# A change to a kernel

A Trainium2 kernel in raw Bass. Each change is traced through the code before it is run; then its result is given, and at the end why.

## The inputs

From the reference program:

~~~python
kernel_name = 'mk_conv_preact_d2_conv_nchw256_r4_2b1e96'
~~~

The reference program's inputs, by name, type and shape:

~~~text
x: float32 [32, 64, 56, 56]
L0_conv_dw_weight: float32 [64, 1, 3, 3]
L0_conv_prelu1_a: float32 [64]
L0_conv_bn1_gamma: float32 [64]
L0_conv_bn1_beta: float32 [64]
L0_conv_bn1_mean: float32 [64]
L0_conv_bn1_var: float32 [64]
L0_conv_pw_weight: float32 [64, 64]
L0_conv_prelu2_a: float32 [64]
L0_conv_bn2_gamma: float32 [64]
L0_conv_bn2_beta: float32 [64]
L0_conv_bn2_mean: float32 [64]
L0_conv_bn2_var: float32 [64]
L1_conv_W: float32 [576, 64]
L1_conv_b: float32 [576]
~~~

## The kernel

This version passes the check below. Parts that the changes do not touch are left out, as marked.

~~~python
from contextlib import ExitStack
import concourse.bass as bass
from concourse import mybir
F32 = mybir.dt.float32
BF16 = mybir.dt.bfloat16
FP16 = mybir.dt.float16
U32 = mybir.dt.uint32
ALU = mybir.AluOpType
ACT = mybir.ActivationFunctionType
AX = mybir.AxisListType
P = 128
RING = 4
X_RING = 3
EPS = 1e-5
def preact_involution_kernel(nc, x, dw, a1, gam1, bet1, mu1, var1, pw, a2, gam2, bet2, mu2, var2, W, b, out):
    B, C, H, WD = x.shape
    KK = 9
    NPIX = H * WD
    TILES = B * C // P
    ROWS = 7
    CH = ROWS * WD
    CHUNKS = H // ROWS
    QUARTERS = CHUNKS // 2
    QP = 2 * CH
    QR = 2 * ROWS
    HP, WP = H + 2, WD + 2
    UNITS = QUARTERS * KK
    SLOTS = 4
    JOBS = CHUNKS // 2
    N_GROUP = 2 * NPIX
    BUFS = 3
    PLANES = 9
    PAIR_K = KK - 1
    assert P == 2 * C and CH <= 512
    x_t = x.rearrange("(n s) c h w -> n (s c) (h w)", s=2)
    out_t = out.rearrange("(n s) c h w -> n (s c) (h w)", s=2)
    with ExitStack() as ctx:
        def sb(name, shape, dt):
            return ctx.enter_context(nc.sbuf_tensor(name, shape, dt))
        def sem(name):
            return ctx.enter_context(nc.semaphore(name))
        xb = sb("xb", [P, X_RING, NPIX], F32)
        signs = sb("signs", [P, 2, HP, WP], BF16)
        q = sb("q", [P, 2, HP, WP], F32)
        mirror = sb("mirror", [P, 2, QUARTERS, ROWS, WP], F32)
        unused = sb("unused", [P, NPIX], BF16)
        ab = sb("ab", [P, 2, 2, 2, CH], BF16)
        prod = sb("prod", [P, BUFS, PLANES, QP], F32)
        ob = sb("ob", [P, QUARTERS, QP], F32)
        st = sb("st", [P, RING, 34], F32)
        prm_rows = sb("prm_rows", [10, P], F32)
        prm = sb("prm", [P, 10], F32)
        ident = sb("ident", [P, P], FP16)
        ident_bf = sb("ident_bf", [P, P], BF16)
        pw_k = sb("pw_k", [P, P], BF16)
        dw_diag = sb("dw_diag", [P, KK, P], BF16)
        pw_block = sb("pw_block", [P, P], BF16)
        pw_a = sb("pw_a", [P, P], BF16)
        pw_b = sb("pw_b", [P, P], BF16)
        ident_sg = sb("ident_sg", [P, P], BF16)
        pw_a_sg = sb("pw_a_sg", [P, P], BF16)
        pw_b_sg = sb("pw_b_sg", [P, P], BF16)
        ident_f32 = sb("ident_f32", [P, P], F32)
        w_t = sb("w_t", [P, KK, C], F32)
        bias = sb("bias", [P, KK], F32)
        col = sb("col", [P, 30], F32)
        minus_half = sb("minus_half", [P, 2], F32)
        minus_k_terms = sb("minus_k_terms", [P, 1], BF16)
        dws = sb("dws", [P, KK], F32)
        RAW = KK * C + C + 2 * KK
        raw = prod[:, 0, 0, 0:RAW]
        LARGE = KK * C + KK
        w_raw, b_raw = raw[:, 0:KK * C], raw[:, KK * C:LARGE]
        pw_raw, dw_raw = raw[:, LARGE:LARGE + C], raw[:, LARGE + C:LARGE + C + KK]
        centred = prod[:, 1, 0:4, :].rearrange("p k n -> p (k n)")
        tap_ps = ctx.enter_context(nc.psum_tensor("tap_ps", [P, SLOTS, 2, 512], F32))
        A1, GAM1, BET1, MU1, VAR1, A2, GAM2, BET2, MU2, VAR2 = range(10)
        (RS1, RS2,
         S1, SA, T1, S2, T2,
         SG, NTAU, A_SC, B_SC, A_BI, B_BI,
         HALF_T0, NEG_HALF_T0, KEEP_A, KEEP_B, STEP_A, STEP_B, W_A, W_B,
         TMP, VE1, VE2,
         SGD, NEG_D, S2_SG, NEG_K, NEG_DK, Z_BI) = range(30)
        SUM0, SH0, NM0, SQ0, SHV0, VAR0, R0, ZS, ZB, INVZ, RATIO, NEG_ZS, HALF_B = range(13)
        SUM1, SH1, NM1, SQ1, SHV1, VARIANCE1, QS, QB, B4, QS_ZS, MEAN1, CEN1, SUM0_B = range(13, 26)
        PART0, ROOT0, INV0, FIX0, PART1, ROOT1, INV1, FIX1 = range(26, 34)
        sums = sb("sums", [P, 2, JOBS], F32)
        scaled = sb("scaled", [P, JOBS], F32)
        squares = sb("squares", [P, JOBS], F32)
        scaled_squares = sb("scaled_squares", [P, JOBS], F32)
        def c_(n):
            return col[:, n:n + 1]
        def two(n):
            return col[:, n:n + 2]
        def p_(n):
            return prm[:, n:n + 1]
        signed_in, rows_in, w_in, prm_turned = sem("signed_in"), sem("rows_in"), sem("w_in"), sem("prm_turned")
        ident_ready, ident32_ready, pads_ready, half_ready = sem("ident_ready"), sem("ident32_ready"), sem("pads_ready"), sem("half_ready")
        rows_too, diag_ready = sem("rows_too"), sem("diag_ready")
        squared = sem("squared")
        x_first, sum0_half, signs_part = sem("x_first"), sem("sum0_half"), sem("signs_part")
        pool_set, dve_set, act_set = sem("pool_set"), sem("dve_set"), sem("act_set")
        var_eps_ready, rs_ready, signs_ready, signs_set = sem("var_eps_ready"), sem("rs_ready"), sem("signs_ready"), sem("signs_set")
        bias_ready, w_turned, pw_turned, k_ready, pwk_ready = sem("bias_ready"), sem("w_turned"), sem("pw_turned"), sem("k_ready"), sem("pwk_ready")
        consts_ready, w_copied = sem("consts_ready"), sem("w_copied")
        x_loaded = [sem(f"x_loaded{i}") for i in range(X_RING)]
        sum0_done, nm0_done, sq0_done, r0_done = sem("sum0_done"), sem("nm0_done"), sem("sq0_done"), sem("r0_done")
        signs_done, inv_z_done, ratio_done = sem("signs_done"), sem("inv_z_done"), sem("ratio_done")
        sum1_done, nm1_done, sq1_done, r1_done = sem("sum1_done"), sem("nm1_done"), sem("sq1_done"), sem("r1_done")
        shuffled = [sem(f"shuffled_{name}") for name in ("mean0", "var0", "mean1", "var1")]
        root0_step, root1_step, root0_done, root1_done = sem("root0_step"), sem("root1_step"), sem("root0_done"), sem("root1_done")
        inv0_done, inv1_done, fix0_step, fix1_step = sem("inv0_done"), sem("inv1_done"), sem("fix0_step"), sem("fix1_step")
        r0_step, r1_step = sem("r0_step"), sem("r1_step")
        last_summed, last_added = sem("last_summed"), sem("last_added")
        q_done, b4_done = sem("q_done"), sem("b4_done")
        mirrored = [sem("mirrored0"), sem("mirrored1")]
        dw_ready, ab_done, pw_ready, relu_done, h_ready, x1_done = (
            sem("dw_ready"), sem("ab_done"), sem("pw_ready"), sem("relu_done"), sem("h_ready"), sem("x1_done"))
        taps_ready, prod_done = sem("taps_ready"), sem("prod_done")
        summed67, summed_wide, summed35, summed = sem("summed67"), sem("summed_wide"), sem("summed35"), sem("summed")
        folded, paired = [sem(f"folded{i}") for i in range(BUFS)], sem("paired")
        mean_added, banks_added = sem("mean_added"), sem("banks_added")
        stored = [sem("stored0"), sem("stored1")]
        def wait(eng, s, value):
            if value > 0:
                eng.wait_ge(s, value)
        class Tile:
            def __init__(self, n):
                self.n, self.slot, self.x_slot, self.par = n, n % RING, n % X_RING, n % 2
                self.first, self.last = n == 0, n == TILES - 1
            def count(self, per, plus=0):
                return self.n * per + plus
            def rounds(self, per=16):
                return (self.n // X_RING + 1) * per
        def tiles(place, g, delay=0):
            for n in range(TILES):
                if UNITS * n + EARLY.get(n, {}).get(place, COURSE[place]) + delay == g:
                    yield Tile(n)
        def jobs(g, delay):
            for j in range(JOBS):
                for t in tiles(f"job{j}", g, delay):
                    yield t, j
        def quarters(g, delay):
            qq, rest = divmod(g - delay, KK)
            if not rest and 0 <= qq < TILES * QUARTERS:
                yield Tile(qq // QUARTERS), qq % QUARTERS
        def taps(g):
            if 0 <= g < TILES * UNITS:
                yield Tile(g // UNITS), g % UNITS
        units = range(-2 * UNITS - 4, TILES * UNITS + 2 * UNITS)
        def quarter(t, qq):
            return t.n * QUARTERS + qq
        def dve_sums(t):
            return t.n == 1
        def on_pool(g):
            return g % QUARTERS in POOLED and g < (TILES - 1) * QUARTERS
        def in_fours(g):
            return on_pool(g) and g % QUARTERS in FOURS
        def in_pairs(g):
            return on_pool(g) and g % QUARTERS in PAIRED
        def paired_early(g):
            return sum(is_kept(n) or in_pairs(n) for n in range(g + 1))
        def in_banks(g):
            return g % QUARTERS in (SUMMED if g < (TILES - 1) * QUARTERS else SUMMED_LAST)
        def is_kept(g):
            return not on_pool(g) and not in_banks(g)
        def pooled(g):
            return sum(on_pool(n) for n in range(g + 1))
        def banked(g):
            return sum(in_banks(n) for n in range(g + 1))
        def kept(g):
            return sum(is_kept(n) for n in range(g + 1))
        def with_mean(g):
            return pooled(g) + banked(g)
        def planes(g):
            return [prod[:, g % BUFS, n, :] for n in range(PLANES)]
        def dw_banks(t, j):
            return tap_ps[:, slots["dw", t.count(JOBS, j)][0], :, :]
        def once(place, g):
            return PROLOGUE[place] == g
        def begins(g):
            if once("turn_w", g):
                yield "w", 0
            for t, u in taps(g):
                yield "tap", g
                if t.last and u == min(ADD_TO_LAST):
                    yield "last", 0
            for t, j in jobs(g, 0):
                yield "dw", t.count(JOBS, j)
            for t, j in jobs(g, PW_DELAY):
                yield "job", t.count(JOBS, j)
        def ends(g):
            if once("copy_w", g):
                yield "w", 0
            for t, j in jobs(g, DW_OVER):
                yield "dw", t.count(JOBS, j)
            for t, j in jobs(g, X1_DELAY):
                yield "job", t.count(JOBS, j)
            for t, u in taps(g):
                if u % KK != PAIR_K or on_pool(g // KK):
                    yield "tap", g
            for t, qq in quarters(g, KK):
                if is_kept(quarter(t, qq)):
                    yield "tap", KK * quarter(t, qq) + PAIR_K
            for t, qq in quarters(g, TAKE_DELAY):
                if in_banks(quarter(t, qq)):
                    yield "tap", KK * quarter(t, qq) + PAIR_K
            for t, j in jobs(g, PW_DELAY):
                if t.first and j == 0:
                    yield "constants", 0
        def slots_in_turn():
            over, found = {}, {}
            holder = [None] * (SLOTS - 1) + [("constants", 0)]
            for g in units:
# ... lines 215 to 225 left out
        def rows3(ap):
            return ap.rearrange("p (a b) -> p a b", b=WD)
        def row(eng, n, v, landed=rows_in):
            eng.dma_start(prm_rows[n:n + 1, :].rearrange("o (s c) -> o s c", s=2),
                          v.rearrange("(o c) -> o c", o=1).unsqueeze(1).broadcast_to([1, 2, C])).then_inc(landed, 16)
        block = ctx.enter_context(nc.Block())
        @block.sync
        def _(sp):
            row(sp, 4, var1)
            sp.dma_start(dw_raw, dw.rearrange("c a i j -> c (a i j)").unsqueeze(0).broadcast_to([2, C, KK])).then_inc(signed_in, 16)
            sp.dma_start(pw_raw, pw.unsqueeze(0).broadcast_to([2, C, C])).then_inc(signed_in, 16)
            sp.dma_start(xb[:, 0, 0:NPIX // 2], x_t[0, :, 0:NPIX // 2]).then_inc(x_first, 16)
            sp.dma_start(xb[:, 0, NPIX // 2:NPIX], x_t[0, :, NPIX // 2:NPIX]).then_inc(x_loaded[0], 16)
            sp.dma_start(xb[:, 1, :], x_t[1]).then_inc(x_loaded[1], 16)
            sp.dma_start(w_raw.rearrange("p (k i) -> p k i", k=KK),
                         W.rearrange("(c k) i -> c k i", k=KK).unsqueeze(0).broadcast_to([2, C, KK, C])).then_inc(w_in, 16)
            sp.dma_start(b_raw, b.rearrange("(c k) -> c k", k=KK).unsqueeze(0).broadcast_to([2, C, KK])).then_inc(w_in, 16)
            for n in range(2, X_RING):
                sp.dma_start(xb[:, n, :], x_t[n]).then_inc(x_loaded[n], 16)
            def store(t, qq):
                alone = t.last and qq >= 2
                if not alone and qq % 2 == 0:
                    return
                if t.last and qq == QUARTERS - 1:
                    sp.wait_ge(last_summed, 2)
                else:
                    sp.wait_ge(summed, quarter(t, qq) + 1)
                first = qq if alone else qq - 1
                sp.dma_start(out_t[t.n, :, first * QP:(qq + 1) * QP].rearrange("p (q n) -> p q n", n=QP),
                             ob[:, first:qq + 1, :]).then_inc(stored[qq // 2], 16)
            def mirror_half(t, half):
                wait(sp, q_done, t.count(2, half + 1))
                for side in range(2):
                    own, other = slice(side * C, side * C + C), slice(P - C - side * C, P - side * C)
                    of_quarters = q[other, t.par, 1:1 + H, :].rearrange("p (q s r) w -> p q s r w", s=2, r=ROWS)
                    sp.dma_start(mirror[own, t.par, 2 * half:2 * half + 2, :, :],
                                 of_quarters[:, 2 * half:2 * half + 2, side, :, :]).then_inc(mirrored[half], 16)
            def load(t):
                sp.wait_ge(q_done, t.count(2, 2 - 2 * X_RING))
                sp.dma_start(xb[:, t.x_slot, :], x_t[t.n]).then_inc(x_loaded[t.x_slot], 16)
            for g in units:
                for t, qq in quarters(g, OUT_DELAY + 1):
                    store(t, qq)
                for half in range(2):
                    for t in tiles(f"q{half}", g, 1):
                        if half == 0:
                            wait(sp, taps_ready, t.count(UNITS, -UNITS))
                        mirror_half(t, half)
                for t in tiles("load", g):
                    if t.n >= X_RING:
                        load(t)
            sp.wait_ge(stored[0], 16 * TILES)
            sp.wait_ge(stored[1], 16 * (TILES + 1))
        @block.gpsimd
        def _(pool):
            pool.memset(ident_f32[:], 0.0).then_inc(pool_set, 1)
            pool.memset(ident[:], 0.0).then_inc(pool_set, 1)
            pool.memset(minus_half[:], -0.5).then_inc(pool_set, 1)
            pool.memset(pw_block[:], 0.0).then_inc(half_ready, 1)
            for n, v in ((0, a1), (7, bet2), (8, mu2)):
                row(pool, n, v, rows_too)
            pool.wait_ge(pool_set, 3)
            pool.affine_select(out=ident_f32[:], in_=ident_f32[:], compare_op=ALU.not_equal, fill=1.0, base=0,
                               pattern=[[-1, P]], channel_multiplier=1).then_inc(ident32_ready, 1)
            pool.affine_select(out=ident[:], in_=ident[:], compare_op=ALU.not_equal, fill=1.0, base=0,
                               pattern=[[-1, P]], channel_multiplier=1).then_inc(ident_ready, 1)
            pool.wait_ge(var_eps_ready, 1)
            pool.tensor_tensor(col[:, RS1:RS2 + 1], col[:, VE1:VE2 + 1], minus_half[:], ALU.pow).then_inc(rs_ready, 1)
            def fold(t, qq):
                g = quarter(t, qq)
                wait(pool, prod_done, KK * g + 6)
                pool.dma_start(prod[:, g % BUFS, 3:6, :], prod[:, g % BUFS, 0:3, :], accum_op=ALU.add,
                               max_dma_last_dim=6 * QP).then_inc(folded[g % BUFS], 16)
            def fold_four(t, qq):
                g = quarter(t, qq)
                wait(pool, prod_done, KK * g + 8)
                pool.dma_start(prod[:, g % BUFS, 4:8, :], prod[:, g % BUFS, 0:4, :], accum_op=ALU.add,
                               max_dma_last_dim=8 * QP).then_inc(folded[g % BUFS], 16)
            def add_early(t, qq):
                g = quarter(t, qq)
                pr = planes(g)
                if in_pairs(g):
                    pool.wait_ge(prod_done, KK * g + 8)
                    pool.tensor_tensor(pr[6], pr[6], pr[7], ALU.add).then_inc(summed67, 1)
                if is_kept(g):
                    pool.wait_ge(paired, kept(g))
                    pool.tensor_tensor(pr[6], pr[6], pr[7], ALU.add).then_inc(summed67, 1)
            def add_wide(t, qq):
                g = quarter(t, qq)
                pr = prod[:, g % BUFS, :, :]
                pool.wait_ge(folded[g % BUFS], 16 * (g // BUFS + 1))
                if in_fours(g):
                    pool.tensor_tensor(pr[:, 4:6, :], pr[:, 4:6, :], pr[:, 6:8, :], ALU.add).then_inc(summed_wide, 1)
                elif on_pool(g) and not in_pairs(g):
                    pool.wait_ge(mean_added, with_mean(g))
                    pool.tensor_tensor(pr[:, 3:6, :], pr[:, 3:6, :], pr[:, 6:9, :], ALU.add).then_inc(summed_wide, 1)
                else:
                    if in_banks(g):
                        pool.wait_ge(mean_added, with_mean(g))
                    else:
                        pool.wait_ge(summed67, paired_early(g))
                    pool.tensor_tensor(pr[:, 3:5, :], pr[:, 3:5, :], pr[:, 5:7, :], ALU.add).then_inc(summed_wide, 1)
            def add35(t, qq):
                g = quarter(t, qq)
                pr = planes(g)
                if in_fours(g):
                    pool.wait_ge(summed_wide, g + 1)
                    pool.wait_ge(mean_added, with_mean(g))
                    pool.tensor_tensor(pr[4], pr[4], pr[8], ALU.add).then_inc(summed35, 1)
                elif in_pairs(g):
                    pool.wait_ge(summed_wide, g + 1)
                    pool.wait_ge(mean_added, with_mean(g))
                    pool.tensor_tensor(pr[3], pr[3], pr[8], ALU.add).then_inc(summed35, 1)
                elif on_pool(g):
                    pool.wait_ge(summed_wide, g + 1)
                    pool.tensor_tensor(pr[3], pr[3], pr[5], ALU.add).then_inc(summed35, 1)
            def final(t, qq):
                g = quarter(t, qq)
                pr = planes(g)
                wait(pool, stored[qq // 2], t.count(16))
                if on_pool(g):
                    pool.wait_ge(summed35, pooled(g))
                else:
                    pool.wait_ge(summed_wide, g + 1)
                pool.tensor_tensor(ob[:, qq, :], pr[5] if in_fours(g) else pr[3], pr[4], ALU.add).then_inc(summed, 1)
            for g in units:
                for t, qq in quarters(g, FOLD_DELAY):
                    if not in_fours(quarter(t, qq)) and not (t.last and qq == QUARTERS - 1):
                        fold(t, qq)
                for t, qq in quarters(g, FOLD_FOUR_DELAY):
                    if in_fours(quarter(t, qq)):
                        fold_four(t, qq)
                for what, delay in ((add_early, EARLY_ADD_DELAY), (add_wide, WIDE_ADD_DELAY),
                                    (add35, LATE_ADD_DELAY), (final, OUT_DELAY)):
                    for t, qq in quarters(g, delay):
                        if not (t.last and qq == QUARTERS - 1):
                            what(t, qq)
        @block.tensor
        def _(pe):
            pe.wait_ge(ident32_ready, 1)
            pe.wait_ge(rows_in, 16 * 7)
            pe.wait_ge(rows_too, 16 * 3)
            pe.matmul(tap_ps[:, 0, 0, 0:10], prm_rows[:], ident_f32[0:10, 0:10], start=True, stop=True).then_inc(prm_turned, 1)
            pe.wait_ge(ident_ready, 1)
            pe.wait_ge(signs_ready, 3)
            pe.matmul(tap_ps[:, SLOTS - 1, 0, 0:P], pw_block[:], ident_bf[:], start=True, stop=True)
            pe.matmul(tap_ps[:, SLOTS - 1, 0, P:2 * P], pw_block[:], ident_sg[:], start=True, stop=True).then_inc(pw_turned, 1)
            def wait_slot(kind, number):
                before = slots[kind, number][1]
                if before is None:
                    return
                was, n = before
                if was == "constants":
                    pe.wait_ge(consts_ready, 1)
                elif was == "w":
                    pe.wait_ge(w_copied, 1)
                elif was == "dw":
                    pe.wait_ge(ab_done, n + 1)
                elif was == "job":
                    pe.wait_ge(x1_done, n + 1)
                elif n % KK == PAIR_K and in_banks(n // KK):
                    pe.wait_ge(mean_added, with_mean(n // KK))
                elif n % KK == PAIR_K and is_kept(n // KK):
                    pe.wait_ge(paired, kept(n // KK))
                else:
                    pe.wait_ge(prod_done, n + 1)
            def turn_w():
                pe.wait_ge(w_in, 16 * 2)
                wait_slot("w", 0)
                for k in range(KK):
                    for side in range(2):
                        own = slice(side * C, side * C + C)
                        last = pe.matmul(tap_ps[own, slots["w", 0][0], k // 8, (k % 8) * C:(k % 8) * C + C], w_raw[own, k * C:k * C + C],
                                         ident_f32[own, own], start=True, stop=True)
                last.then_inc(w_turned, 1)
            def unit(t, u):
                qq, k = divmod(u, KK)
                g = t.count(UNITS, u)
                slot = slots["tap", g][0]
                wait_slot("tap", g)
                if g == 0:
                    pe.wait_ge(w_copied, 1)
                for half in range(2):
                    if u == half * UNITS // 2:
                        pe.wait_ge(mirrored[half], t.count(32, 32))
                for out_side in range(2):
                    for side in range(2):
                        own, to = slice(side * C, side * C + C), slice(out_side * C, out_side * C + C)
                        first = (2 * qq + side) * ROWS + 1
                        moving = q[own, t.par, first:first + ROWS, 1:1 + WD] if side == out_side else mirror[own, t.par, qq, :, 1:1 + WD]
                        mm = pe.matmul(rows3(tap_ps[to, slot, side, 0:CH]), w_t[own, k, :], moving, start=True, stop=True)
                mm.then_inc(taps_ready, 1)
            def add_in_banks(t, qq, k):
                g = quarter(t, qq)
                slot = slots["tap", KK * g + PAIR_K][0]
                pe.wait_ge(prod_done, KK * (g + 1))
                for half in range(2):
                    mm = pe.matmul(tap_ps[:, slot, half, 0:CH], ident_f32[:], prod[:, g % BUFS, k, half * CH:half * CH + CH],
                                   start=False, stop=(k == 6), skip_group_check=True)
                if k == 6:
                    mm.then_inc(banks_added, 1)
            def add_to_last(k):
                g = TILES * QUARTERS - 1
                slot = slots["last", 0][0]
                if k == 0:
                    wait_slot("last", 0)
                pe.wait_ge(prod_done, KK * g + k + 1)
                for half in range(2):
                    mm = pe.matmul(tap_ps[:, slot, half, 0:CH], ident_f32[:], prod[:, g % BUFS, k, half * CH:half * CH + CH],
                                   start=(k == 0), stop=(k == PAIR_K - 3))
                if k == PAIR_K - 3:
                    mm.then_inc(last_added, 1)
            def depthwise(t, j, taps):
                if t.n < 2 and taps.start == 0:
                    pe.wait_ge(signs_part, j + 1 if t.first else 5 + j // 2)
                elif j == 0 and taps.start == 0:
                    pe.wait_ge(signs_done, t.count(1, -1))
                banks = dw_banks(t, j)
# ... lines 444 to 456 left out
                    mm.then_inc(dw_ready, 1)
            def pointwise(t, j):
                slot = slots["job", t.count(JOBS, j)][0]
                if t.first and j == 0:
                    pe.wait_ge(pwk_ready, 1)
                    pe.matmul(tap_ps[:, SLOTS - 1, 1, 0:1], pw_k[:], minus_k_terms[:], start=True, stop=True).then_inc(k_ready, 1)
                    pe.wait_ge(consts_ready, 1)
                wait_slot("job", t.count(JOBS, j))
                pe.wait_ge(ab_done, t.count(JOBS, j + 1))
                for n, pw_n in enumerate((pw_a, pw_b)):
                    for chunk in range(2):
                        own = slice(chunk * C, chunk * C + C)
                        for image in range(2):
                            to = slice(image * C, image * C + C)
                            mm = pe.matmul(tap_ps[to, slot, chunk, 0:CH], pw_n[own, own], ab[own, j % 2, n, image, :],
                                           start=(n == 0), stop=(n == 1))
                mm.then_inc(pw_ready, 1)
            def add_h(t, j):
                slot = slots["job", t.count(JOBS, j)][0]
                pe.wait_ge(relu_done, t.count(JOBS, j + 1))
                for n, pw_n in enumerate((pw_a_sg, pw_b_sg)):
                    for chunk in range(2):
                        own = slice(chunk * C, chunk * C + C)
                        for image in range(2):
                            to = slice(image * C, image * C + C)
                            mm = pe.matmul(tap_ps[to, slot, chunk, 0:CH], pw_n[own, own], ab[own, j % 2, n, image, :],
                                           start=False, stop=(n == 1), skip_group_check=True)
                mm.then_inc(h_ready, 1)
            pe.wait_ge(diag_ready, 1)
            for g in units:
                if once("turn_w", g):
                    turn_w()
                for t, u in taps(g):
                    unit(t, u)
                    if t.last and u in ADD_TO_LAST:
                        for k in ADD_TO_LAST[u]:
                            add_to_last(k)
                for k, delay in ((7, BANK_DELAY), (6, BANK_DELAY + 1)):
                    for t, qq in quarters(g, delay):
                        if in_banks(quarter(t, qq)):
                            add_in_banks(t, qq, k)
                for part in range(3):
                    for t, j in jobs(g, part):
                        depthwise(t, j, range(3 * part, 3 * part + 3))
                for t, j in jobs(g, PW_DELAY):
                    pointwise(t, j)
                for t, j in jobs(g, ADD_H_DELAY):
                    add_h(t, j)
        @block.scalar
        def _(act):
            def acts(o, i, f, **kw):
                return nc.scalar.activation(o, i, f, **kw)
            for n, v in ((9, var2), (5, a2), (1, gam1), (3, mu1), (2, bet1), (6, gam2)):
                row(nc.scalar, n, v)
            act.wait_ge(signed_in, 16 * 2)
            act.wait_ge(half_ready, 1)
            acts(dws[:], dw_raw, ACT.Sign).then_inc(act_set, 1)
            acts(pw_block[0:C, 0:C], pw_raw[0:C, :], ACT.Sign)
            acts(pw_block[C:P, C:P], pw_raw[C:P, :], ACT.Sign).then_inc(signs_ready, 1)
            def s_(t, n):
                return st[:, t.slot, n:n + 1]
            junk = [None]
            def junk_free(done, value):
                if junk[0]:
                    act.wait_ge(*junk[0])
                junk[0] = done, value
            def conv_act(t, j):
                act.wait_ge(dw_ready, t.count(JOBS, j + 1))
                wait(act, h_ready, t.count(JOBS, j - 1))
                if t.first and j == 0:
                    act.wait_ge(signs_set, 1)
                banks = dw_banks(t, j)
                acts(ab[:, j % 2, 0, :, :], banks[:, :, 0:CH], ACT.Sign, scale=c_(A_SC), bias=c_(A_BI))
                acts(ab[:, j % 2, 1, :, :], banks[:, :, 0:CH], ACT.Sign, scale=c_(B_SC), bias=c_(B_BI)).then_inc(ab_done, 1)
            def relu_act(t, j):
                slot = slots["job", t.count(JOBS, j)][0]
                act.wait_ge(pw_ready, t.count(JOBS, j + 1))
                bank = tap_ps[:, slot, :, 0:CH]
                acts(bank, bank, ACT.Relu, scale=c_(NEG_D), bias=c_(NEG_DK)).then_inc(relu_done, 1)
            def sum0_first(t):
                for part, ready in ((SUM0, x_first), (SUM0_B, x_loaded[0])):
                    half = slice(part // SUM0_B * NPIX // 2, (part // SUM0_B + 1) * NPIX // 2)
                    act.wait_ge(ready, 16)
                    acts(unused[:, half], xb[:, 0, half], ACT.Copy, scale=-1.0 / N_GROUP, accum_out=s_(t, part)).then_inc(sum0_half, 1)
                act.wait_ge(sum0_half, 2)
                acts(s_(t, SUM0), s_(t, SUM0), ACT.Identity, bias=s_(t, SUM0_B)).then_inc(sum0_done, 1)
                junk[0] = sum0_half, 2
            def sum0(t):
                if t.first:
                    sum0_first(t)
                    return
                act.wait_ge(x_loaded[t.x_slot], t.rounds())
                junk_free(sum0_done, t.count(1, 1))
                acts(unused[:], xb[:, t.x_slot, :], ACT.Copy, scale=-1.0 / N_GROUP, accum_out=s_(t, SUM0)).then_inc(sum0_done, 1)
            def square0(t):
                junk_free(sq0_done, t.count(1, 1))
                acts(unused[:], xb[:, t.x_slot, :], ACT.Square, bias=s_(t, NM0), accum_out=s_(t, SQ0)).then_inc(sq0_done, 1)
            def sum1(t):
                act.wait_ge(x1_done, t.count(JOBS, JOBS))
                wait(act, sum1_done, t.count(1, 0))
                acts(scaled[:], sums[:, t.par, :], ACT.Identity, scale=s_(t, NEG_ZS), bias=s_(t, HALF_B),
                     accum_out=s_(t, SUM1)).then_inc(sum1_done, 1)
            def square1(t):
                act.wait_ge(shuffled[2], t.count(1, 1))
                acts(s_(t, NM1), s_(t, SUM1), ACT.Identity, bias=s_(t, SH1)).then_inc(nm1_done, 1)
                act.wait_ge(nm1_done, t.count(2, 1))
                acts(s_(t, CEN1), s_(t, ZB), ACT.Identity, bias=s_(t, NM1)).then_inc(nm1_done, 1)
                act.wait_ge(nm1_done, t.count(2, 2))
                junk_free(sq1_done, t.count(1, 1))
                acts(unused[:], xb[:, t.x_slot, :], ACT.Square, scale=s_(t, ZS), bias=s_(t, CEN1), accum_out=s_(t, SQ1)).then_inc(sq1_done, 1)
            def signs_second(a, z):
                acts(signs[:, 1, 1 + a:1 + z, 1:1 + WD], rows3(xb[:, 1, :])[:, a:z, :], ACT.Sign,
                     bias=s_(Tile(1), NM0)).then_inc(signs_part, 1)
            def sign0(t):
                if not dve_sums(t):
                    act.wait_ge(shuffled[0], t.count(1, 1))
                    acts(s_(t, NM0), s_(t, SUM0), ACT.Identity, bias=s_(t, SH0)).then_inc(nm0_done, 1)
# ... lines 574 to 585 left out
            def root(t, shuf, own, other, part, var, root_, step, done):
                act.wait_ge(shuf, t.count(1, 1))
                acts(s_(t, part), s_(t, other), ACT.Copy, scale=1.0 / N_GROUP, bias=EPS).then_inc(step, 1)
                act.wait_ge(step, t.count(2, 1))
                acts(s_(t, var), s_(t, own), ACT.Identity, scale=1.0 / N_GROUP, bias=s_(t, part)).then_inc(step, 1)
                act.wait_ge(step, t.count(2, 2))
                acts(s_(t, root_), s_(t, var), ACT.Sqrt).then_inc(done, 1)
            def inverse_root(t, inv_done, var, inv, fix, out, fix_step):
                act.wait_ge(inv_done, t.count(1, 1))
                acts(s_(t, fix), s_(t, var), ACT.Identity, scale=s_(t, inv)).then_inc(fix_step, 1)
                act.wait_ge(fix_step, t.count(3, 1))
                acts(s_(t, fix), s_(t, fix), ACT.Identity, scale=s_(t, inv)).then_inc(fix_step, 1)
                act.wait_ge(fix_step, t.count(3, 2))
                acts(s_(t, fix), s_(t, fix), ACT.Copy, scale=-0.5, bias=1.5).then_inc(fix_step, 1)
                act.wait_ge(fix_step, t.count(3, 3))
                return acts(s_(t, out), s_(t, fix), ACT.Identity, scale=s_(t, inv))
            def root0(t):
                root(t, shuffled[1], SQ0, SHV0, PART0, VAR0, ROOT0, root0_step, root0_done)
            def root1(t):
                root(t, shuffled[3], SQ1, SHV1, PART1, VARIANCE1, ROOT1, root1_step, root1_done)
            def scales0(t):
                if t.first:
                    act.wait_ge(consts_ready, 1)
                inverse_root(t, inv0_done, VAR0, INV0, FIX0, R0, fix0_step).then_inc(r0_step, 1)
                act.wait_ge(r0_step, t.count(2, 1))
                acts(s_(t, ZS), s_(t, R0), ACT.Copy, bias=1.0).then_inc(r0_step, 1)
                act.wait_ge(r0_step, t.count(2, 2))
                acts(s_(t, ZB), s_(t, NM0), ACT.Identity, scale=s_(t, R0), bias=c_(Z_BI))
                acts(s_(t, NEG_ZS), s_(t, ZS), ACT.Copy, scale=-1.0 / N_GROUP).then_inc(r0_done, 1)
                act.wait_ge(r0_done, t.count(1, 1))
                acts(s_(t, HALF_B), s_(t, ZB), ACT.Copy, scale=-0.5 / JOBS)
            def q_pass(t):
                if t.first:
                    act.wait_ge(pads_ready, 8)
                    act.wait_ge(bias_ready, 1)
                inverse_root(t, inv1_done, VARIANCE1, INV1, FIX1, QS, fix1_step).then_inc(r1_step, 1)
                acts(s_(t, MEAN1), s_(t, NM1), ACT.Copy, scale=-1.0)
                act.wait_ge(r1_step, t.count(1, 1))
                acts(s_(t, QS_ZS), s_(t, QS), ACT.Copy, scale=s_(t, ZS))
                acts(s_(t, QB), s_(t, CEN1), ACT.Copy, scale=s_(t, QS)).then_inc(r1_done, 1)
                act.wait_ge(r1_done, t.count(1, 1))
                wait(act, prod_done, t.count(UNITS, -UNITS))
            def q_half(t, half):
                a, z = half * H // 2, (half + 1) * H // 2
                acts(q[:, t.par, 1 + a:1 + z, 1:1 + WD], rows3(xb[:, t.x_slot, :])[:, a:z, :], ACT.Identity,
                     scale=s_(t, QS_ZS), bias=s_(t, QB)).then_inc(q_done, 1)
            def centre_bias(t):
                acts(s_(t, B4), s_(t, VARIANCE1), ACT.Identity, scale=s_(t, QS), bias=bias[:, 4:5]).then_inc(b4_done, 1)
            def add_mean(t, qq):
                g = quarter(t, qq)
                if on_pool(g):
                    act.wait_ge(prod_done, KK * (g + 1))
                    acts(prod[:, g % BUFS, 8, :], prod[:, g % BUFS, 8, :], ACT.Identity, bias=s_(t, MEAN1)).then_inc(mean_added, 1)
            def take_from_banks(t, qq):
                g = quarter(t, qq)
                if in_banks(g):
                    act.wait_ge(banks_added, banked(g))
                    acts(prod[:, g % BUFS, 6, :].rearrange("p (j n) -> p j n", j=2),
                         tap_ps[:, slots["tap", KK * g + PAIR_K][0], :, 0:CH], ACT.Identity,
                         bias=s_(t, MEAN1)).then_inc(mean_added, 1)
            for g in units:
                for t, qq in quarters(g, MEAN_DELAY):
# ... lines 648 to 654 left out
                for place, what in (("sum0", sum0), ("sign0", sign0), ("square0", square0), ("root0", root0), ("scales0", scales0),
                                    ("sum1", sum1), ("square1", square1), ("root1", root1), ("q0", q_pass)):
                    for t in tiles(place, g):
                        if not (dve_sums(t) and what in (sum0, square0)):
                            what(t)
                for half in range(2):
# ... lines 661 to 667 left out
        def _(dve):
            v = nc.vector
            steps = [0]
            def then(ins):
                steps[0] += 1
                ins.then_inc(dve_set, 1)
                dve.wait_ge(dve_set, steps[0])
            def s_(t, n):
                return st[:, t.slot, n:n + 1]
            PAIR = [i ^ 1 for i in range(32)]
            def shuffle(t, ready, own, other, shuf):
                wait(dve, ready, t.count(1, 1))
                v.stream_shuffle(s_(t, other), s_(t, own), PAIR).then_inc(shuf, 1)
            def mean0(t):
                shuffle(t, sum0_done, SUM0, SH0, shuffled[0])
            def sum0(t):
                dve.wait_ge(x_loaded[t.x_slot], t.rounds())
                v.tensor_scalar(centred, xb[:, t.x_slot, :], -1.0 / N_GROUP, None, ALU.mult, ALU.add,
                                accum_out=s_(t, SUM0)).then_inc(sum0_done, 1)
            def square_piece(t, n):
                piece = centred[:, n * QP:(n + 1) * QP]
                then(v.tensor_scalar(piece, xb[:, t.x_slot, n * QP:(n + 1) * QP], s_(t, NM0), None, ALU.add))
                v.scalar_tensor_tensor(piece, piece, 1.0, piece, ALU.mult, ALU.mult,
                                       accum_out=squares[:, n:n + 1]).then_inc(squared, 1)
            def square0(t):
                dve.wait_ge(squared, JOBS)
                v.tensor_scalar(scaled_squares[:], squares[:], 1.0, None, ALU.mult, ALU.add,
                                accum_out=s_(t, SQ0)).then_inc(sq0_done, 1)
            def nm0(t):
                dve.wait_ge(shuffled[0], t.count(1, 1))
                v.tensor_scalar(s_(t, NM0), s_(t, SUM0), s_(t, SH0), None, ALU.add).then_inc(nm0_done, 1)
                dve.wait_ge(nm0_done, t.count(1, 1))
            def var0(t):
                shuffle(t, sq0_done, SQ0, SHV0, shuffled[1])
            def mean1(t):
                shuffle(t, sum1_done, SUM1, SH1, shuffled[2])
            def var1(t):
                shuffle(t, sq1_done, SQ1, SHV1, shuffled[3])
# ... lines 706 to 764 left out
            def copy_w():
                dve.wait_ge(w_turned, 1)
                slot = slots["w", 0][0]
                v.tensor_copy(w_t[:, 0:8, :].rearrange("p k c -> p (k c)"), tap_ps[:, slot, 0, :])
                v.tensor_copy(w_t[:, 8, :], tap_ps[:, slot, 1, 0:C]).then_inc(w_copied, 1)
            def inv_z(t):
                dve.wait_ge(r0_step, t.count(2, 2))
                v.reciprocal(s_(t, INVZ), s_(t, ZS)).then_inc(inv_z_done, 1)
            def ratio(t):
                dve.wait_ge(inv_z_done, t.count(1, 1))
                v.tensor_scalar(s_(t, RATIO), s_(t, INVZ), c_(S2_SG), None, ALU.mult).then_inc(ratio_done, 1)
            def x1_sum(t, j):
                if j == 0:
                    dve.wait_ge(ratio_done, t.count(1, 1))
                dve.wait_ge(h_ready, t.count(JOBS, j + 1))
                xj = xb[:, t.x_slot, j * QP:(j + 1) * QP].rearrange("p (a n) -> p a n", a=2)
                slot = slots["job", t.count(JOBS, j)][0]
                v.scalar_tensor_tensor(xj, tap_ps[:, slot, :, 0:CH], s_(t, RATIO), xj, ALU.mult, ALU.add,
                                       accum_out=sums[:, t.par, j:j + 1]).then_inc(x1_done, 1)
            def invert0(t):
                dve.wait_ge(root0_done, t.count(1, 1))
                v.reciprocal(s_(t, INV0), s_(t, ROOT0)).then_inc(inv0_done, 1)
            def invert1(t):
                dve.wait_ge(root1_done, t.count(1, 1))
                v.reciprocal(s_(t, INV1), s_(t, ROOT1)).then_inc(inv1_done, 1)
            def product(t, u):
# ... lines 791 to 803 left out
                psum = tap_ps[:, slots["tap", t.count(UNITS, u)][0], :, 0:CH]
                place = psum if k == PAIR_K and not on_pool(g) else prod[:, g % BUFS, k, :].rearrange("p (j n) -> p j n", j=2)
                v.scalar_tensor_tensor(
                    place.rearrange("p j (a b) -> p j a b", b=WD),
                    psum.rearrange("p j (a b) -> p j a b", b=WD),
                    s_(t, B4) if k == 4 else bias[:, k:k + 1],
                    q[:, t.par, r:r + QR, dx:dx + WD].rearrange("p (j a) b -> p j a b", j=2),
                    ALU.add, ALU.mult).then_inc(prod_done, 1)
            def pair(t, qq):
                g = quarter(t, qq)
                if not is_kept(g):
                    return
                dve.wait_ge(prod_done, KK * (g + 1))
                into = prod[:, g % BUFS, 7, :].rearrange("p (j n) -> p j n", j=2)
                v.scalar_tensor_tensor(into, tap_ps[:, slots["tap", KK * g + PAIR_K][0], :, 0:CH], s_(t, MEAN1), into,
                                       ALU.add, ALU.add).then_inc(paired, 1)
            def last_quarter(t):
                ob_n, g = QUARTERS - 1, quarter(t, QUARTERS - 1)
                two_banks = tap_ps[:, slots["last", 0][0], :, 0:CH]
                six, seven = (prod[:, g % BUFS, k, :].rearrange("p (j n) -> p j n", j=2) for k in (6, 7))
                dve.wait_ge(last_added, 1)
                v.scalar_tensor_tensor(two_banks, two_banks, 0.0, six, ALU.add, ALU.add).then_inc(last_summed, 1)
                dve.wait_ge(last_summed, 1)
                dve.wait_ge(paired, kept(g))
                dve.wait_ge(stored[1], t.count(16))
                v.scalar_tensor_tensor(ob[:, ob_n, :].rearrange("p (j n) -> p j n", j=2), two_banks, 0.0, seven,
                                       ALU.add, ALU.add).then_inc(last_summed, 1)
            for g in units:
# ... lines 832 to 849 left out
                for place, what in (("mean0", mean0), ("var0", var0), ("invert0", invert0), ("mean1", mean1), ("var1", var1),
                                    ("invert1", invert1), ("inv_z", inv_z), ("ratio", ratio)):
                    for t in tiles(place, g):
                        if not (dve_sums(t) and what is mean0):
                            what(t)
            last_quarter(Tile(TILES - 1))
COURSE = {
# ... lines 857 to 881 left out
EARLY = {
# ... lines 883 to 917 left out
        'job0': -38,
        'job1': -29,
        'job2': -24,
        'job3': -18,
        'sum1': -9,
        'mean1': -10,
        'square1': -9,
        'var1': -9,
        'root1': -9,
        'invert1': -8,
        'q0': -9,
        'q1': -5,
        'b4': 1},
    2: {
        'sum0': -62,
        'mean0': -65,
        'sign0': -55,
        'square0': -54,
        'var0': -50,
        'root0': -49,
        'invert0': -48,
        'scales0': -48,
        'inv_z': -40,
        'ratio': -35,
        'job0': -40,
        'job1': -34,
        'job2': -32,
        'job3': -27},
}
PROLOGUE = {
    'bias': -59,
    'turn_w': -44,
    'copy_w': -45,
    'signs_rest': -38,
    'square_0': -51,
    'square_1': -60,
    'square_2': -53,
    'square_3': -46,
}
AB_DELAY = 4
RELU_DELAY = 6
ADD_TO_LAST = {30: (0,), 31: (1,), 32: (2,), 35: (3, 4, 5)}
PW_DELAY = 6
ADD_H_DELAY = 7
X1_DELAY = 8
FOLD_DELAY = 1
EARLY_ADD_DELAY = 10
MEAN_DELAY = 13
WIDE_ADD_DELAY = 17
LATE_ADD_DELAY = 20
POOLED = 0, 1, 2, 3
FOURS = 0,
PAIRED = ()
FOLD_FOUR_DELAY = 6
SUMMED = ()
SUMMED_LAST = 0, 1
BANK_DELAY = 11
TAKE_DELAY = 16
DW_OVER = 4
OUT_DELAY = 25
_INS = ["x", "L0_conv_dw_weight", "L0_conv_prelu1_a", "L0_conv_bn1_gamma", "L0_conv_bn1_beta", "L0_conv_bn1_mean",
        "L0_conv_bn1_var", "L0_conv_pw_weight", "L0_conv_prelu2_a", "L0_conv_bn2_gamma", "L0_conv_bn2_beta",
        "L0_conv_bn2_mean", "L0_conv_bn2_var", "L1_conv_W", "L1_conv_b"]
def kernel(**inputs):
    import numpy as _np
    import concourse.bacc as _bacc
    from concourse import mybir as _mybir
    from concourse.bass_utils import run_bass_kernel_spmd as _run
    nc = _bacc.Bacc("TRN2", target_bir_lowering=False, num_devices=1)
    arrays, args = {}, []
    for name in _INS:
        a = _np.ascontiguousarray(inputs[name])
        arrays[f"in_{name}_dram"] = a
        args.append(nc.dram_tensor(f"in_{name}_dram", a.shape, _mybir.dt.from_np(a.dtype), kind="ExternalInput").ap())
    shape = inputs["x"].shape
    args.append(nc.dram_tensor("out_0_dram", shape, _mybir.dt.from_np(_np.dtype("float32")), kind="ExternalOutput").ap())
    preact_involution_kernel(nc, *args)
    r = _run(nc, [arrays], core_ids=[0])
    return r.results[0]["out_0_dram"]
~~~

## The check

Each version is built for the chip and then run in the instruction-level simulator with its race detector on. The run must end, and the outputs must be finite and agree with the reference within bounds. A version can fail by a data race, a semaphore race, a deadlock, NaN or inf, wrong values, a read of memory that it has not written, or a refusal by the build. The simulator fills memory that was never written with NaN and refuses most reads of bytes that still belong to an earlier tile.

## Change 1, to the kernel above

~~~diff
--- before.py
+++ after.py
@@ -67,6 +67,7 @@
         minus_half = sb("minus_half", [P, 2], F32)
         minus_k_terms = sb("minus_k_terms", [P, 1], BF16)
         dws = sb("dws", [P, KK], F32)
+        root_of_zero = sb("root_of_zero", [P, 1], F32)
         RAW = KK * C + C + 2 * KK
         raw = prod[:, 0, 0, 0:RAW]
         LARGE = KK * C + KK
@@ -156,10 +157,6 @@
             return g % QUARTERS in POOLED and g < (TILES - 1) * QUARTERS
         def in_fours(g):
             return on_pool(g) and g % QUARTERS in FOURS
-        def in_pairs(g):
-            return on_pool(g) and g % QUARTERS in PAIRED
-        def paired_early(g):
-            return sum(is_kept(n) or in_pairs(n) for n in range(g + 1))
         def in_banks(g):
             return g % QUARTERS in (SUMMED if g < (TILES - 1) * QUARTERS else SUMMED_LAST)
         def is_kept(g):
@@ -278,12 +275,14 @@
             sp.wait_ge(stored[1], 16 * (TILES + 1))
         @block.gpsimd
         def _(pool):
+            for n, v in ((0, a1), (7, bet2)):
+                row(pool, n, v, rows_too)
+            pool.memset(pw_block[:], 0.0).then_inc(half_ready, 1)
+            for n, v in ((8, mu2), (2, bet1), (6, gam2)):
+                row(pool, n, v, rows_too)
             pool.memset(ident_f32[:], 0.0).then_inc(pool_set, 1)
             pool.memset(ident[:], 0.0).then_inc(pool_set, 1)
             pool.memset(minus_half[:], -0.5).then_inc(pool_set, 1)
-            pool.memset(pw_block[:], 0.0).then_inc(half_ready, 1)
-            for n, v in ((0, a1), (7, bet2), (8, mu2)):
-                row(pool, n, v, rows_too)
             pool.wait_ge(pool_set, 3)
             pool.affine_select(out=ident_f32[:], in_=ident_f32[:], compare_op=ALU.not_equal, fill=1.0, base=0,
                                pattern=[[-1, P]], channel_multiplier=1).then_inc(ident32_ready, 1)
@@ -304,9 +303,6 @@
             def add_early(t, qq):
                 g = quarter(t, qq)
                 pr = planes(g)
-                if in_pairs(g):
-                    pool.wait_ge(prod_done, KK * g + 8)
-                    pool.tensor_tensor(pr[6], pr[6], pr[7], ALU.add).then_inc(summed67, 1)
                 if is_kept(g):
                     pool.wait_ge(paired, kept(g))
                     pool.tensor_tensor(pr[6], pr[6], pr[7], ALU.add).then_inc(summed67, 1)
@@ -316,14 +312,14 @@
                 pool.wait_ge(folded[g % BUFS], 16 * (g // BUFS + 1))
                 if in_fours(g):
                     pool.tensor_tensor(pr[:, 4:6, :], pr[:, 4:6, :], pr[:, 6:8, :], ALU.add).then_inc(summed_wide, 1)
-                elif on_pool(g) and not in_pairs(g):
+                elif on_pool(g):
                     pool.wait_ge(mean_added, with_mean(g))
                     pool.tensor_tensor(pr[:, 3:6, :], pr[:, 3:6, :], pr[:, 6:9, :], ALU.add).then_inc(summed_wide, 1)
                 else:
                     if in_banks(g):
                         pool.wait_ge(mean_added, with_mean(g))
                     else:
-                        pool.wait_ge(summed67, paired_early(g))
+                        pool.wait_ge(summed67, kept(g))
                     pool.tensor_tensor(pr[:, 3:5, :], pr[:, 3:5, :], pr[:, 5:7, :], ALU.add).then_inc(summed_wide, 1)
             def add35(t, qq):
                 g = quarter(t, qq)
@@ -332,10 +328,6 @@
                     pool.wait_ge(summed_wide, g + 1)
                     pool.wait_ge(mean_added, with_mean(g))
                     pool.tensor_tensor(pr[4], pr[4], pr[8], ALU.add).then_inc(summed35, 1)
-                elif in_pairs(g):
-                    pool.wait_ge(summed_wide, g + 1)
-                    pool.wait_ge(mean_added, with_mean(g))
-                    pool.tensor_tensor(pr[3], pr[3], pr[8], ALU.add).then_inc(summed35, 1)
                 elif on_pool(g):
                     pool.wait_ge(summed_wide, g + 1)
                     pool.tensor_tensor(pr[3], pr[3], pr[5], ALU.add).then_inc(summed35, 1)
@@ -363,8 +355,8 @@
         @block.tensor
         def _(pe):
             pe.wait_ge(ident32_ready, 1)
-            pe.wait_ge(rows_in, 16 * 7)
-            pe.wait_ge(rows_too, 16 * 3)
+            pe.wait_ge(rows_in, 16 * 5)
+            pe.wait_ge(rows_too, 16 * 5)
             pe.matmul(tap_ps[:, 0, 0, 0:10], prm_rows[:], ident_f32[0:10, 0:10], start=True, stop=True).then_inc(prm_turned, 1)
             pe.wait_ge(ident_ready, 1)
             pe.wait_ge(signs_ready, 3)
@@ -506,10 +498,11 @@
         def _(act):
             def acts(o, i, f, **kw):
                 return nc.scalar.activation(o, i, f, **kw)
-            for n, v in ((9, var2), (5, a2), (1, gam1), (3, mu1), (2, bet1), (6, gam2)):
+            for n, v in ((9, var2), (5, a2), (1, gam1), (3, mu1)):
                 row(nc.scalar, n, v)
+            act.wait_ge(half_ready, 1)
+            acts(root_of_zero[:], pw_block[:, 0:1], ACT.Sqrt)
             act.wait_ge(signed_in, 16 * 2)
-            act.wait_ge(half_ready, 1)
             acts(dws[:], dw_raw, ACT.Sign).then_inc(act_set, 1)
             acts(pw_block[0:C, 0:C], pw_raw[0:C, :], ACT.Sign)
             acts(pw_block[C:P, C:P], pw_raw[C:P, :], ACT.Sign).then_inc(signs_ready, 1)
@@ -967,7 +960,6 @@
 LATE_ADD_DELAY = 20
 POOLED = 0, 1, 2, 3
 FOURS = 0,
-PAIRED = ()
 FOLD_FOUR_DELAY = 6
 SUMMED = ()
 SUMMED_LAST = 0, 1
~~~

### Trace

1. The hunks, in order.
- `root_of_zero`: new SBUF tensor [P, 1] F32.
- `in_pairs` and `paired_early` are deleted.
- Pool prologue: rows 0 and 7 first, then the `pw_block` memset (`half_ready`), then rows 8, 2, 6, then the three memsets with `pool_set`.
- `add_early`, `add_wide`, `add35`: `in_pairs` branches removed, and `paired_early(g)` becomes `kept(g)` in a wait on `summed67`.
- PE: the `rows_in` target goes from 112 to 80, `rows_too` from 48 to 80.
- ACT: issues four rows instead of six, waits `half_ready` before `signed_in`, and adds a `Sqrt` from `pw_block[:, 0:1]` into `root_of_zero`.
- `PAIRED = ()` is deleted.

2. Space for `root_of_zero`. `job0` to `job3` with `JOBS = CHUNKS // 2` give CHUNKS 8 and H 56; WD is taken as 56, so CH is 392, QP 784 and NPIX 3136. Bytes per partition: xb 37632, signs 13456, q 26912, mirror 12992, unused 6272, ab 6272, prod 84672, ob 12544; subtotal 200752. Then st 544, prm_rows 512, prm 40, ident, ident_bf and pw_k 768, dw_diag 2304, six 256-byte blocks 1536, ident_f32 512, w_t 2304, and bias, col, minus_half, minus_k_terms and dws 202, the four sum tensors 80. The total is 209554 before the change. The usable space is about 208 KiB, about 212,800, so about 3,250 bytes remain. The new tensor takes 4 bytes, or 32 if padded; padding of the dozen or so small tensors costs a few hundred. It fits.

3. Do the parameter rows still all arrive, once each? SP issues row 4 on `rows_in`. ACT issues 9, 5, 1, 3 on `rows_in`. Pool issues 0, 7, 8, 2, 6 on `rows_too`. The union is 0 to 9 with no repeat, so every partition of `prm_rows` that the first matmul reads is written. The value pairing is kept: `(2, bet1)` and `(6, gam2)` match BET1 = 2 and GAM2 = 6.

4. Are the two counts right? On `rows_in` there are 1 + 4 = 5 DMAs of 16, so 80, and the PE waits 16 * 5. On `rows_too` there are 2 + 3 = 5, so 80, and the PE waits 16 * 5. The Trainium skill states that only the full count of a DMA's semaphore means all its data has landed; both waits ask for the complete total over all five DMAs, so no partial mix of increments can satisfy them. Waits on these two in the left-out DVE and ACT lines cannot be seen; of the printed waits only these two name them.

5. Can these DMAs stall in a cycle? SP issues row 4 as its first instruction. ACT issues its four before any wait. Pool issues its five before `pool.wait_ge(pool_set, 3)`, and that needs only Pool's own memsets. Nothing in the prologue blocks the PE's inputs.

6. Is a Pool-issued row legal? `row(pool, n, v, rows_too)` was already used there for rows 0, 7 and 8 with the same shape: F32 to F32, no transpose. Rows 2 and 6 have the same form from `bet1` and `gam2`. The source repeats through `broadcast_to`; the destination names each element once.

7. Pool memset order. `pw_block` is written by the memset and touches no bytes of `prm_rows`. `pool_set` reaches 3 after ident_f32, ident and minus_half, whatever precedes them. The `affine_select` calls and the `pow` on `minus_half` sit after `wait_ge(pool_set, 3)`. The Pool cores' lack of a barrier between consecutive instructions does not matter, since that wait still separates producer and reader.

8. ACT's new read. Who writes `pw_block[:, 0:1]` first? The Pool memset, all 128 partitions and 128 columns, `.then_inc(half_ready, 1)`. The printed code increments `half_ready` once, and `act.wait_ge(half_ready, 1)` stands directly before the `Sqrt`. The read meets zeros on every partition, and sqrt(0) is 0, finite. BF16 in and F32 out in SBUF are ordinary operands, and `ACT.Sqrt` without bias is used in `root`.

9. Does the new read race with the later writes to `pw_block`? On the same engine follow `wait_ge(signed_in, 32)`, the `dws` Sign, then `acts(pw_block[0:C, 0:C], ...)`, which overwrites column 0 on partitions 0 to 63. The second Sign writes columns 64 to 127, which column 0 avoids. So the only hazard is a write after read, with no semaphore between the two instructions. The Trainium skill gives ScalarE as a strict FIFO, and the hazard it measured without a semaphore is read-after-write, where a later read sees stale data. Here the earlier instruction reads one element per partition and an unrelated activation lies between. A later write would have to overtake the first instruction's single read, which an in-order pipeline does not do. The detector's strictness on this is the residual risk: the code guards successive writes to `unused` with `junk_free`, but those are write after write.

10. `root_of_zero` itself is written once and read nowhere in the printed code, so no reader, no second writer and no stale value exist. It can only leave an activation table chosen early; every later function gets its load placed by the compiler.

11. Does moving `half_ready` before `signed_in` drop an ordering? Both waits still precede `acts(dws[:], dw_raw, ...)` and both Sign writes to `pw_block`. `dw_raw` and `pw_raw` lie in `prod` and are covered by the two `signed_in` DMAs of 16 each. Pool reaches the memset without any wait, so ACT cannot deadlock there.

12. The `in_pairs` removal. `PAIRED = ()` made `in_pairs(g)` false for every g. `paired_early(g)` was thus the sum of `is_kept(n)`, which is `kept(g)`. With POOLED 0 to 3 and `g < (TILES - 1) * QUARTERS`, quarters of early tiles are pooled: g % 4 = 0 takes the fours branch, the others the three-plane add, as before. In the last tile, quarters 0 and 1 are banked, 2 and 3 kept. For quarter 2, `kept` is 1, `add_early` waits `paired >= 1` and increments `summed67` to 1, and `add_wide` waits 1. Quarter 3 is skipped on Pool. Counts of `summed_wide` and `summed35` are unchanged, since no removed branch ever executed.

13. Leftover uses of the deleted names? No printed line still uses `in_pairs`, `paired_early` or `PAIRED`. The left-out parts of ACT, DVE and `product`, and the left-out `depthwise`, `sign0` and `slots_in_turn` lines, cannot be judged.

14. Weighing. Row counts balance at 80 and 80, all ten rows are loaded, the pair code was dead, and space holds. The riskiest new access is the `Sqrt` read of `pw_block[:, 0:1]`: `act.wait_ge(half_ready, 1)` closes it against the memset, and ScalarE's FIFO closes it against the later Sign. The forecast is that the version will pass.

Verdict before the run: it passes the check (chance of passing: 92 in 100).

### Result

The version failed with a data race.

~~~text
RaceCondition: Single-core race (core 0)
WRITE(pw_block) without proper synchronization with prior op READ(pw_block) which is Activation instruction #5, but this WRITE is only synchronized with Activation instructions through #0.
Prior Instruction I-7495 : ACT Activation wait:S[half_ready]>=1 out=[dt.float32@root_of_zero_set:[[1, 128], [1, 1]]] in=[dt.bfloat16@pw_block_set:[[128, 128], [1, 1]], 0, 1, 0] func=ActivationFunctionType.Sqrt 
Current Instruction I-7498 : ACT Activation out=[dt.bfloat16@pw_block_set:[[128, 64], [1, 64]]] in=[dt.float32@prod_set+585:[[21168, 64], [1, 64]], 0, 1, 0] func=ActivationFunctionType.Sign 
~~~

## Why change 1 failed

Another version passed the same check. Against the failing version:

~~~diff
--- before.py
+++ after.py
@@ -67,7 +67,7 @@
         minus_half = sb("minus_half", [P, 2], F32)
         minus_k_terms = sb("minus_k_terms", [P, 1], BF16)
         dws = sb("dws", [P, KK], F32)
-        root_of_zero = sb("root_of_zero", [P, 1], F32)
+        zero = sb("zero", [P, 2], F32)
         RAW = KK * C + C + 2 * KK
         raw = prod[:, 0, 0, 0:RAW]
         LARGE = KK * C + KK
@@ -277,6 +277,7 @@
         def _(pool):
             for n, v in ((0, a1), (7, bet2)):
                 row(pool, n, v, rows_too)
+            pool.memset(zero[:, 0:1], 0.0).then_inc(half_ready, 1)
             pool.memset(pw_block[:], 0.0).then_inc(half_ready, 1)
             for n, v in ((8, mu2), (2, bet1), (6, gam2)):
                 row(pool, n, v, rows_too)
@@ -500,8 +501,8 @@
                 return nc.scalar.activation(o, i, f, **kw)
             for n, v in ((9, var2), (5, a2), (1, gam1), (3, mu1)):
                 row(nc.scalar, n, v)
-            act.wait_ge(half_ready, 1)
-            acts(root_of_zero[:], pw_block[:, 0:1], ACT.Sqrt)
+            act.wait_ge(half_ready, 2)
+            acts(zero[:, 1:2], zero[:, 0:1], ACT.Sqrt)
             act.wait_ge(signed_in, 16 * 2)
             acts(dws[:], dw_raw, ACT.Sign).then_inc(act_set, 1)
             acts(pw_block[0:C, 0:C], pw_raw[0:C, :], ACT.Sign)
~~~

The added `acts(root_of_zero[:], pw_block[:, 0:1], ACT.Sqrt)` reads column 0 of `pw_block` on all 128 partitions. Two activations later, `acts(pw_block[0:C, 0:C], pw_raw[0:C, :], ACT.Sign)` overwrites that column on partitions 0 to 63. The message names exactly this pair: I-7495 the read, I-7498 the write.

The `Sqrt` increments no semaphore, and the only wait between the two, `signed_in`, concerns DMAs; the `half_ready` wait stands before the `Sqrt` and concerns the Pool memset. So the write counts as synchronized with Activation instructions only "through #0", while the read is #5. Between two activations, a write after a read needs a wait or an explicit drain that covers the reader; as the message shows, queue order does not count.

In the repair, `zero` gets its own memset, and the `Sqrt` reads `zero[:, 0:1]` and writes `zero[:, 1:2]`. No activation then reads `pw_block` before the `Sign` writes. That removes the conflict itself. The target of 2 on `half_ready` covers both memsets.

On a chip, harm is unlikely: the Trainium skill calls ScalarE's queue strict FIFO, the earlier instruction reads one element per partition, and `root_of_zero` is read by no printed line (not run).

The trace in hindsight. Step 9 went wrong. It found the exact pair and then closed it: "A later write would have to overtake the first instruction's single read, which an in-order pipeline does not do." That argues about the chip, while the check asks for a synchronizing wait. It assumed the detector accepts queue order for write-after-read, and put aside `junk_free` because that guards write after write. The printed code shows the opposite habit within ACT: `act.wait_ge(sum0_half, 2)` and the `fix_step` chain order ACT against itself by semaphores, and the `fix_step` lines read and rewrite the same `FIX0` column. The `Sqrt` carries no `.then_inc`, the only wait between it and the `Sign` is on `signed_in`, raised by DMAs that SP issues without having waited for ACT, and no explicit drain stands between them, so nothing covers it. Step 14 repeated the error with "ScalarE's FIFO closes it against the later Sign".

Step 2's sum holds: the listed entries total 209554.

To carry over. When an activation that increments no semaphore is added to read a buffer that a later activation overwrites, look for a wait or an explicit drain that covers that reader; under this check, queue order between activations does not close a write-after-read.
